# A change to a kernel

A Trainium2 kernel in raw Bass. Each change is traced through the code before it is run; then its result is given, and at the end why.

## The inputs

The reference program's inputs, by name, type and shape:

~~~text
x: float32 [128, 64, 1024]
itok_B_0_7: int32 [128]
itok_B_0_23: int32 [128]
itok_B_3_7: int32 [128]
itok_B_78_3631: int32 [128]
L0_cond_W: float32 [1024, 1024]
L0_cond_Wr: float32 [8, 1024]
L0_cond_A: float32 [8, 16, 1024]
L0_cond_B: float32 [8, 1024, 16]
L1_cond_W: float32 [1024, 1024]
L1_cond_b: float32 [1024]
L1_cond_lora_As: float32 [32, 1024, 16]
L1_cond_lora_Bs: float32 [32, 16, 1024]
L2_cond_weight: float32 [8, 1024, 1024]
L3_cond_log_dt: float32 [64]
L3_cond_C: float32 [64, 64, 2]
L3_cond_log_A_real: float32 [64, 64]
L3_cond_A_imag: float32 [64, 64]
L3_cond_D: float32 [64]
~~~

## The kernel

This version passes the check below. Parts that the changes do not touch are left out, as marked.

~~~python
from contextlib import ExitStack
import concourse.bass as bass
from concourse import mybir
ALU = mybir.AluOpType
ACT = mybir.ActivationFunctionType
AX = mybir.AxisListType
F32 = mybir.dt.float32
F32R = mybir.dt.float32r
I32 = mybir.dt.int32
U32 = mybir.dt.uint32
BF16 = mybir.dt.bfloat16
P = 128
BATCHES, STEPS, D = 128, 64, 1024
KB = D // P
# ... lines 15 to 18 left out
TOK = 512
TILES = BATCHES * STEPS // TOK
TB = TOK // STEPS
SUB = TOK // P
AW = (KB + 1) * RANK
HALF = 512
FW = EXPERTS0 + ER
# ... lines 26 to 31 left out
SLOTS = (BATCHES + EXPERTS2) // 2
PLACES = 2 * SLOTS
T_READ, T_WRITE, T_PAR, T_RANK, T_FREE = 0, 144, 288, 360, 432
T_EXPERT, T_COUNT, T_SLOTS = 440, 448, 449
T_WIDTH = 450
FULL = BATCHES // 2
NS = 64
QN, RN = 32, 32
HT = STEPS // TILES
KROW = 2304
QOFF = 1152
MID = D // 4
# ... lines 44 to 52 left out
def both(nc, name, shape, ctx):
    return (ctx.enter_context(nc.sbuf_tensor(name + "_hi", shape, F32R)),
            ctx.enter_context(nc.sbuf_tensor(name + "_lo", shape, F32R)))
# ... lines 56 to 60 left out
def scope(nc):
    ctx = ExitStack()
    def sb(name, shape, dt=F32):
        return ctx.enter_context(nc.sbuf_tensor(name, shape, dt))
    def ps(name, shape):
        return ctx.enter_context(nc.psum_tensor(name, shape, F32))
    def sem(name):
        return ctx.enter_context(nc.semaphore(name))
# ... lines 69 to 71 left out
ROWS = KB + 1
BLOCKS = PASSES * ROWS
AHEAD = 22
def layers01_phase(nc, keep, across, io):
    ctx, sb, ps, sem = scope(nc)
    with ctx:
# ... lines 78 to 99 left out
        h1_hi, h1_lo = both(nc, "h1", [P, TOK], ctx)
# ... lines 101 to 112 left out
        lg = sb("lg", [P, 3, SUB, 8])
        top = sb("top", [P, SUB, 8])
# ... lines 115 to 120 stand in the diff
        whole = scratch[:, 0:3 * HT * QN].rearrange("p (i h q) -> p i h q", i=3, h=HT)
        acoef = turns[:, 1]
        kout = decay[0:QN, 0]
# ... lines 124 to 140 left out
        before = early("before", [P, P])
# ... lines 142 to 149 left out
        own_low = early("own_low", [P, TB])
# ... lines 151 to 166 left out
        aim = early("aim", [P, STEPS])
        cre = early("cre", [P, STEPS])
# ... lines 169 to 175 stand in the diff
        q_raw = [m_raw[0], m_raw[1], x_raw[1]]
        p_out = [ps(f"p_out{i}", [P, TOK]) for i in range(4)]
# ... lines 178 to 200 left out
        consts_ready = sem("consts_ready")
# ... lines 202 to 236 left out
        h1_product = sem("h1_product")
        h1_hi_ready = sem("h1_hi_ready")
        g_ready = sem("g_ready")
        h1_ready = sem("h1_ready")
# ... lines 241 to 264 left out
        with nc.Block() as block:
            @block.sync
            def _(sp):
# ... lines 268 to 328 left out
                for g in range(1, BLOCKS - 3):
# ... lines 330 to 344 left out
                    if g in (12, 13):
                        half = g - 12
# ... lines 347 to 366 left out
                first = sp.value_load(keep["tbl"][0:1, T_EXPERT:T_EXPERT + 1], min_val=0, max_val=EXPERTS2 - 1)
# ... lines 368 to 371 left out
            def _(pool):
                n = [0]
                def step(ins):
                    n[0] += 1
                    ins.then_inc(pool_step, 1)
                    pool.wait_ge(pool_step, n[0])
                ident = keep["ident"]
                def diag_s(g):
                    m = g % ROWS
                    if m < KB:
                        pool.wait_ge(s_loaded[g % 3], 16 * (g // 3 + 1))
                        blk = s_raw[g % 3][:, m, :]
                        pool.tensor_tensor(blk, blk, ident[:], ALU.add).then_inc(s_diag, 1)
                def diag_q(r):
                    if on_diagonal(r):
# ... lines 387 to 389 left out
                        pool.tensor_tensor(blk, blk, ident[:], ALU.add).then_inc(q_diag, 1)
# ... lines 391 to 411 stand in the diff
                                       channel_multiplier=1, compare_op=ALU.is_equal, fill=0.0))
                    step(pool.affine_select(out=before[:], in_=ones[:], pattern=[[1, P]], base=0,
                                       channel_multiplier=-1, compare_op=ALU.is_gt, fill=0.0))
# ... lines 415 to 428 stand in the diff
                diag_s(0)
                small_constants()
                diag_s(1)
                pool.sem_inc(pa_ready, 3)
                def split_pa(t, first=False, halves=range(2)):
                    for half in halves:
                        batches = TB if first else TB // 2 * (half + 1)
                        pool.wait_ge(pa_loaded, t * (TB * 16) + 16 * batches)
# ... lines 437 to 453 left out
                def split_b(t):
# ... lines 455 to 457 left out
                    for half in range(2):
                        rows = slice(half * P // 2, (half + 1) * P // 2)
# ... lines 460 to 463 left out
                def store_k(t):
# ... lines 465 to 467 left out
                    first = QOFF + P - 1
# ... lines 469 to 591 left out
            def _(dve):
# ... lines 593 to 612 left out
                def step(ins, signal=table_step):
                    counts[signal] = counts.get(signal, 0) + 1
                    ins.then_inc(signal, 1)
                    dve.wait_ge(signal, counts[signal])
# ... lines 617 to 672 left out
                def slot_entries():
# ... lines 674 to 682 left out
                    dve.sem_inc(tables_done, 1)
                def gate_biases():
                    step(dve.tensor_scalar(keep["adapter"][:], adp_i[:], 0, ADAPTERS - 1, ALU.max, ALU.min),
                         adapter_ready)
                    step(dve.tensor_copy(keep["length"][:], len_i[:]))
                    step(dve.tensor_scalar(keep["dskip"][:], keep["dskip"][:], 1.0, None, ALU.add))
                    step(dve.tensor_copy(lang[:], lang_i[:]))
# ... lines 690 to 696 stand in the diff
                def rates():
                    step(dve.tensor_scalar(sk[:, T0, :], ldt[:], 1.4426950408889634, None, ALU.mult))
                    step(dve.tensor_scalar(sk[:, T1, :], sk[:, T0, :], ROUND, ROUND, ALU.add, ALU.subtract))
# ... lines 700 to 775 left out
                def take_tokens(t):
# ... lines 777 to 787 left out
                    dve.wait_ge(tok_taken, t * (2 * SUB) + 2 * SUB + 4)
# ... lines 789 to 791 left out
                    dve.wait_ge(dve_step, t * GATE_STEPS + n)
# ... lines 793 to 799 stand in the diff
                        gate_step(t, 2 * s + 2, dve.max(top[:, s, :], lg[:, 1, s, :]))
                        dve.sem_inc(dve_passed, 1)
                        gate_step(t, 2 * s + 3, dve.max_index(topi[:, s, :], top[:, s, :], lg[:, 1, s, :]))
                    dve.tensor_tensor(wt[:, 0, :], top[:, :, 1], top[:, :, 0], ALU.subtract).then_inc(gap_ready, 1)
# ... lines 804 to 826 left out
                def parts(product, hi, lo, product_ready, hi_ready, ready, t):
# ... lines 828 to 831 left out
                    dve.tensor_tensor(lo, scratch, hi, ALU.subtract).then_inc(ready, 1)
# ... lines 833 to 839 left out
                def ranks1(t):
                    dve.wait_ge(ranks_done, t + 2)
# ... lines 842 to 848 stand in the diff
                        others = slice((1 - half) * P // 2, (2 - half) * P // 2)
                        dve.wait_ge(b_hi_ready, t * 2 + half + 1)
                        dve.tensor_tensor(b_both[others, half, :], w_raw[rows, :], b_both[rows, half, :], ALU.subtract
                                          ).then_inc(b_ready, 1)
                DRE, UF, CR, CI = range(4)
# ... lines 854 to 886 stand in the diff
                    dve.wait_ge(k_parts, t * 6 + 6)
                    dve.tensor_tensor(qcoef, acoef[:, :, 0:QUARTERS], acoef[:, :, QN - QUARTERS:QN], ALU.add
                                      ).then_inc(k_coefs, 1)
                def k_take(t):
                    dve.wait_ge(k_done, t + 1)
                    dve.tensor_copy(kout, p_gt[0:QN, 0:HT * RN].rearrange(
                        "q (h r) -> q h r", r=RN)).then_inc(k_copied, 1)
                    dve.tensor_copy(qout, p_gt[QN:QN + QUARTERS, 0:HT * RN].rearrange(
                        "q (h r) -> q h r", r=RN)).then_inc(k_copied, 1)
# ... lines 896 to 957 left out
            def _(pe):
# ... lines 959 to 1045 left out
                def tile(t, par, ahead=True):
                    x_hi, x_lo = x_parts[par]
                    for o in range(KB):
# ... lines 1049 to 1060 left out
                        cols = slice(first, first + P)
# ... lines 1062 to 1101 left out
XS = 4
def layers23_phase(nc, keep, across, io):
    ctx, sb, ps, sem = scope(nc)
    with ctx:
# ... lines 1106 to 1109 left out
        w_raw = sb("w2_raw", [P, 4, D])
        x_sb = raw_under(nc, "x3_sb", [P, XS, D])
        x_raw = sb("x2_raw", [P, 2, 2, KB, STEPS])
# ... lines 1113 to 1121 stand in the diff
            size = 4
            for n in shape[1:]:
                size *= n
            room[0] += size
            assert room[0] <= w_end
# ... lines 1127 to 1133 stand in the diff
        v_raw = after_weights("v_raw", [P, MID])
        d_raw = after_weights("d_raw", [P, MID])
        d_parts = [both_after(f"d{i}", [P, 2, P]) for i in range(2)]
# ... lines 1137 to 1144 stand in the diff
        w_loaded = [sem(f"w2_loaded{i}") for i in range(4)]
        w_diag = sem("w2_diag")
        w_hi_ready = sem("w2_hi_ready")
        w_chunk = sem("w2_chunk")
        x_loaded = [sem(f"x2_loaded{i}") for i in range(2)]
# ... lines 1150 to 1160 stand in the diff
            return engine.value_load(tbl[0:1, T_SLOTS:T_SLOTS + 1], min_val=FULL, max_val=SLOTS)
        t_loaded = [sem(f"t_loaded{i}") for i in range(2)]
# ... lines 1163 to 1168 stand in the diff
        v_taken = sem("v_taken")
        d_taken = sem("d_taken")
        d_hi_ready = sem("d_hi_ready")
        d_ready = sem("d_ready")
        pool_passed3 = sem("pool_passed3")
        dve_passed = sem("dve_passed3")
        mid_done = sem("mid_done")
        mid_copied = sem("mid_copied")
        y_done = sem("y_done")
# ... lines 1178 to 1181 left out
        iota_ready = sem("iota_ready")
        mask_ready = sem("mask_ready")
        q_strips = bass.AP(tensor=io["kpad"].tensor, offset=QOFF + P, ap=[[KROW, STEPS], [1, P], [1, QSTRIP]])
        def q_cols(first):
            return slice(TSTRIP + first - P, TSTRIP + first - P + MID)
        with nc.Block() as block:
            @block.sync
            def _(sp):
# ... lines 1190 to 1197 left out
                def load_channel(h, slot):
                    sp.wait_ge(straight, h + 1)
                    sp.dma_start(x_sb[:, slot, :],
                                 io["x3"][0:BATCHES, bass.ds(h, 1), :].rearrange("b a c -> b (a c)")
                                 ).then_inc(x3_loaded[slot], 16)
                def load_t(h, par):
                    sp.wait_ge(t_ready, h + 1)
                    sp.dma_start(t_raw[par][:, 0:TSTRIP],
                                 io["toeplitz"][bass.ds(h, 1), :, 0:TSTRIP].rearrange("a p c -> p (a c)")
                                 ).then_inc(t_loaded[par], 16)
                    sp.dma_start(t_raw[par][:, TSTRIP:TQ],
                                 q_strips[bass.ds(h, 1)].rearrange("a p c -> p (a c)")
                                 ).then_inc(t_loaded[par], 16)
                with sp.Fori(0, FULL // 2 + 1) as i:
# ... lines 1212 to 1225 stand in the diff
                for n in range(XS):
                    if n + 1 < XS:
                        load_t(STEPS - XS + n + 1, (n + 1) % 2)
# ... lines 1229 to 1231 left out
            def _(pool):
                def expert(u, par):
# ... lines 1234 to 1243 left out
                    for k in range(KB):
# ... lines 1245 to 1249 left out
                        pool.sem_inc(pool_passed, 1)
# ... lines 1251 to 1253 left out
                        pool.tensor_tensor(w_lo[:, par, k, :], raw, w_hi[:, par, k, :], ALU.subtract
# ... lines 1255 to 1260 stand in the diff
                for k in range(KB):
# ... lines 1262 to 1264 left out
                with pool.If(count > 1):
                    expert(1, 1)
                with pool.Fori(1, EXPERTS2 // 2) as i:
# ... lines 1268 to 1275 stand in the diff
                    pool.sem_inc(pool_passed3, 1)
                    pool.tensor_scalar(t_parts[par][0][:], t_raw[par][:], 1.0, 0.0, ALU.mult, ALU.add).then_inc(t_hi_ready, 1)
# ... lines 1278 to 1284 stand in the diff
            def _(act):
                def x_hi(s, par, n):
                    act.wait_ge(x_loaded[par], n * 32)
                    act.wait_ge(slot_done, s)
                    act.copy(x_parts[par][0][:].rearrange("p k (b n) -> p b k n", b=2), x_raw[:, par]
                             ).then_inc(x_hi_ready, 1)
# ... lines 1291 to 1307 stand in the diff
                        act.copy(x_parts[0][0][:].rearrange("p k (b n) -> p b k n", b=2), x_raw[:, 0]
                                 ).then_inc(x_hi_ready, 1)
                    act.wait_ge(first_diag, k + 1)
                    act.copy(w_hi[:, 0, k, :], first_raw[k]).then_inc(first_hi, 1)
                with act.Fori(0, FULL // 2) as i:
                    x_hi(2 * i + 1, 1, i + 1)
                    take(2 * i, 0, i + 1)
# ... lines 1315 to 1330 stand in the diff
                    act.wait_ge(d_ready, h + 1)
                    act.copy(v_raw[:], p_u[:, MID:2 * MID]).then_inc(v_taken, 1)
                    act.copy(u_parts[par][0][:].rearrange("p k b -> p (k b)"), p_u[:]
                             ).then_inc(u_hi_ready, 1)
                def straighten(h, slot, n):
                    act.wait_ge(x3_loaded[slot], 16 * n)
                    act.wait_ge(out_stored[slot], 16 * n)
                    act.copy(out_sb[:, slot, :].rearrange("p (k c) -> p k c", c=P),
                             x_sb[:, slot, :].rearrange("p (k c) -> p k c", c=P)[:, :, ::-1]).then_inc(straight, 1)
                def d_hi(h, par):
                    act.wait_ge(d_taken, h + 1)
                    act.copy(d_parts[par][0][:].rearrange("p j b -> p (j b)"), d_raw[:]).then_inc(d_hi_ready, 1)
                def take_mid(h, par):
                    act.wait_ge(mid_done, h + 1)
                    act.wait_ge(out_ready, h * 2 + 2)
                    act.copy(mid[:, par, :], p_m[par][:, 0:MID]).then_inc(mid_copied, 1)
                def store(h, slot):
                    act.wait_ge(out_ready, h * 2 + 6)
                    act.dma_start(io["out"][:, bass.ds(h, 1), :].rearrange("b a c -> b (a c)"),
                                  out_sb[:, slot, :]).then_inc(out_stored[slot], 16)
                for n in range(XS):
# ... lines 1352 to 1363 stand in the diff
                        store(XS * i + n, n)
                        take_mid(XS * i + n + 1, 1 - n % 2)
                        straighten(XS * i + n + 2, (n + 2) % XS, i + 1 + (n + 2) // XS)
# ... lines 1367 to 1379 left out
            def _(dve):
                def x_lo(s, par):
                    dve.wait_ge(x_hi_ready, s + 1)
                    hi, lo = [part[:].rearrange("p k (b n) -> p b k n", b=2) for part in x_parts[par]]
# ... lines 1384 to 1390 stand in the diff
                for k in range(KB):
# ... lines 1392 to 1396 left out
                with dve.Fori(0, FULL // 2) as i:
                    x_lo(2 * i + 1, 1)
                    take(2 * i, 0, i + 1)
# ... lines 1400 to 1405 stand in the diff
                        if s >= FULL + 2:
                            x_lo(s, s % 2)
                        take(s, s % 2, s // 2 + 1)
                def u_lo(h, par):
                    dve.wait_ge(u_hi_ready, h + 1)
                    dve.wait_ge(v_taken, h + 1)
                    dve.tensor_tensor(d_raw[:], p_u[:, 0:MID], v_raw[:], ALU.subtract).then_inc(d_taken, 1)
                    dve.tensor_tensor(u_parts[par][1][:].rearrange("p k b -> p (k b)"), p_u[:],
                                      u_parts[par][0][:].rearrange("p k b -> p (k b)"), ALU.subtract
                                      ).then_inc(u_ready, 1)
                    dve.wait_ge(d_hi_ready, h + 1)
                    d_hi, d_lo = [part[:].rearrange("p j b -> p (j b)") for part in d_parts[par]]
                    dve.tensor_tensor(d_lo, d_raw[:], d_hi, ALU.subtract).then_inc(d_ready, 1)
                def finish(h, par, slot):
                    dve.wait_ge(mid_copied, h + 3)
                    dve.wait_ge(straight, h + XS + 1)
                    dve.wait_ge(y_done, h + 3)
                    third = p_y[par][:, 2 * MID:3 * MID]
                    fourth = p_y[par][:, 3 * MID:D]
                    dve.tensor_tensor(third, third, mid[:, par, :], ALU.add).then_inc(y_mixed, 1)
                    dve.tensor_tensor(fourth, fourth, mid[:, par, :], ALU.subtract).then_inc(y_mixed, 1)
                    keeps = mask[:].bitcast(U32)
                    dve.copy_predicated(out_sb[:, slot, 0:HALF], keeps[:, 0:HALF], p_y[par][:, 0:HALF]
                                        ).then_inc(out_ready, 1)
                    dve.wait_ge(y_mixed, h * 2 + 2)
                    dve.sem_inc(dve_passed, 1)
                    dve.copy_predicated(out_sb[:, slot, HALF:D], keeps[:, HALF:D], p_y[par][:, HALF:D]
                                        ).then_inc(out_ready, 1)
# ... lines 1434 to 1445 stand in the diff
                for n in range(XS):
                    h = STEPS - XS + n
# ... lines 1448 to 1451 left out
            def _(pe):
                def slot(s, par):
# ... lines 1454 to 1459 left out
                    for n in range(2):
                        out = p_out[par][:, n * HALF:(n + 1) * HALF]
                        cols = slice(n * HALF, (n + 1) * HALF)
                        for k in range(KB):
                            if n == 0:
                                pe.wait_ge(w_chunk, rank * KB + (k + 5))
                            hi = w_hi[:, bass.ds(wpar, 1), k, cols].rearrange("p a c -> p (a c)")
                            lo = w_lo[:, bass.ds(wpar, 1), k, cols].rearrange("p a c -> p (a c)")
# ... lines 1468 to 1474 stand in the diff
                    slot(2 * i, 0)
                    slot(2 * i + 1, 1)
                taken = slots_taken(pe)
# ... lines 1478 to 1480 left out
                def turn(h, slot, n):
                    pe.wait_ge(x3_loaded[slot], 16 * n)
                    pe.wait_ge(u_ready, h + 1)
                    for k in range(KB):
                        last = pe.transpose(p_u[:, k * P:(k + 1) * P],
                                            x_sb[:, slot, k * P:(k + 1) * P], keep["ident"][:])
                    last.then_inc(turned, 1)
                def convolve(h, par):
                    u_hi, u_lo = u_parts[par]
                    d_hi, d_lo = d_parts[par]
                    t_hi, t_lo = t_parts[par]
                    out = p_y[par]
                    pe.wait_ge(u_ready, h + 2)
                    pe.wait_ge(d_ready, h + 2)
                    pe.wait_ge(t_ready, h + 3)
                    pe.wait_ge(mid_copied, h + 1)
                    for w, t in ((d_hi, t_hi), (d_hi, t_lo), (d_lo, t_hi)):
                        for j in range(2):
                            last = pe.matmul(p_m[par][:, 0:MID], w[:, j, :],
                                             t[:, 2 * MID - j * P:3 * MID - j * P],
                                             start=(w is d_hi and t is t_hi and j == 0), stop=(w is d_lo and j == 1))
                    last.then_inc(mid_done, 1)
                    pe.wait_ge(out_ready, h * 2 + 2)
                    for half in range(2):
                        for k in range(KB // 2):
                            for w, t in ((u_hi, t_hi), (u_hi, t_lo), (u_lo, t_hi)):
                                pe.matmul(out[:, half * HALF + k * P:(half + 1) * HALF], w[:, half * KB // 2 + k, :],
                                          t[:, 0:HALF - k * P], start=(k == 0 and w is u_hi and t is t_hi),
                                          stop=(half == 0 and k == KB // 2 - 1 and w is u_lo))
                    for quarter, block, lag in ((3, 0, 2 * MID), (3, 1, 2 * MID - P), (2, 2, MID), (2, 3, MID - P)):
                        for w, t in ((u_hi, t_hi), (u_hi, t_lo), (u_lo, t_hi)):
# ... lines 1512 to 1519 stand in the diff
                for n in range(XS):
# ... lines 1521 to 1524 left out
def bass_cond_resid(nc, io):
    ctx = ExitStack()
    with ctx:
        def sb(name, shape, dt=F32):
            return ctx.enter_context(nc.sbuf_tensor(name, shape, dt))
        keep = {
# ... lines 1531 to 1546 stand in the diff
            "w2_loaded": [ctx.enter_context(nc.semaphore(f"first_w2_loaded{k}")) for k in range(KB)],
            "w2_raw": nc.alloc_sbuf_tensor_at("first_w2_raw", [P, KB, D], F32, offset=nc.sbuf_base),
# ... lines 1549 to 1582 left out
    io = {name: nc.dram_tensor(name + "_dram", value.shape, mybir.dt.from_np(value.dtype), kind="ExternalInput").ap()
          for name, value in arrays.items()}
# ... lines 1585 to 1587 left out
        io[name] = nc.dram_tensor(name + "_dram", shape, F32, kind="Internal").ap()
# ... lines 1589 to 1593 left out
~~~

## The check

Each version is built for the chip and then run in the instruction-level simulator with its race detector on. The run must end, and the outputs must be finite and agree with the reference within bounds. A version can fail by a data race, a semaphore race, a deadlock, NaN or inf, wrong values, a read of memory that it has not written, or a refusal by the build. The simulator fills memory that was never written with NaN and refuses most reads of bytes that still belong to an earlier tile.

## Change 1, to the kernel above

~~~diff
--- before.py
+++ after.py
@@ -115,6 +115,11 @@
         topi = sb("topi", [P, SUB, 8], U32)
         topf = sb("topf", [P, SUB, 2])
         wt = sb("wt", [P, 5, SUB])
+        own2 = sb("own2", [P, TB])
+        gate_bias = sb("gate_bias", [P, STEPS, 8], BF16)
+        co = sb("co", [P, 4, STEPS])
+        lq = sb("lq", [P, 2, QN])
+        off = sb("off", [P, 3])
         turns_by_row = sb("turns", [P, HT, 3, QN])
         turns = turns_by_row[:].rearrange("p h i q -> p i h q")
         decay = sb("decay", [P, 2, HT, QN])
@@ -169,7 +174,6 @@
         cim = early("cim", [P, STEPS])
         lar = early("lar", [P, STEPS])
         bits = early("bits", [P, STEPS], I32)
-        co = keep["co"]
         DT, AR, DIM, EM, T0, T1, MAG, SI, CO, NR, NI, IV, SH, T2, T3 = range(15)
         DRE, UF, CR, CI = range(4)
         q_parts = [m_parts[0], m_parts[1], x_parts[1]]
@@ -391,21 +395,21 @@
                 def small_constants():
                     pool.memset(zrow[:], 0.0).then_inc(zeros_ready, 1)
                     step(pool.memset(keep["zero"][:], 0.0))
-                    step(pool.memset(keep["off"][0:NS, 0:1], 0.25))
-                    step(pool.memset(keep["off"][NS:P, 0:1], 0.5))
-                    step(pool.memset(keep["off"][0:NS, 1:2], 0.25))
-                    step(pool.memset(keep["off"][NS:P, 1:2], 0.0))
-                    step(pool.memset(keep["off"][0:NS, 2:3], 0.5))
-                    step(pool.memset(keep["off"][NS:P, 2:3], 0.25))
+                    step(pool.memset(off[0:NS, 0:1], 0.25))
+                    step(pool.memset(off[NS:P, 0:1], 0.5))
+                    step(pool.memset(off[0:NS, 1:2], 0.25))
+                    step(pool.memset(off[NS:P, 1:2], 0.0))
+                    step(pool.memset(off[0:NS, 2:3], 0.5))
+                    step(pool.memset(off[NS:P, 2:3], 0.25))
                     step(pool.iota(iota_f[:], [[1, 144]], base=0, channel_multiplier=0,
                                    allow_small_or_imprecise_dtypes=True))
                     step(pool.iota(iota_p[:], [[0, 1]], base=0, channel_multiplier=1,
                                    allow_small_or_imprecise_dtypes=True))
                     step(pool.iota(keep["iota8"][:], [[1, 8]], base=0, channel_multiplier=0,
                                    allow_small_or_imprecise_dtypes=True))
-                    step(pool.iota(keep["lq"][:, 0, :], [[1, 32]], base=0, channel_multiplier=0,
+                    step(pool.iota(lq[:, 0, :], [[1, 32]], base=0, channel_multiplier=0,
                                    allow_small_or_imprecise_dtypes=True))
-                    step(pool.iota(keep["lq"][:, 1, :], [[RN, 32]], base=0, channel_multiplier=0,
+                    step(pool.iota(lq[:, 1, :], [[RN, 32]], base=0, channel_multiplier=0,
                                    allow_small_or_imprecise_dtypes=True))
                 def wide_constants():
                     step(pool.affine_select(out=keep["anti"][:], in_=ones[:], pattern=[[1, P]], base=1 - P,
@@ -415,14 +419,14 @@
                     step(pool.affine_select(out=tri[:], in_=ones[:, 0:64].rearrange("p (a b) -> p a b", a=8),
                                        pattern=[[1, 8], [-1, 8]], base=0, channel_multiplier=0,
                                        compare_op=ALU.is_ge, fill=0.0))
-                    for first, own in ((0, own_low), (P // 2, keep["own2"])):
+                    for first, own in ((0, own_low), (P // 2, own2)):
                         step(pool.memset(own[:], 2.0))
                         halves = own[:].rearrange("p (a b) -> p a b", a=2)
                         step(pool.affine_select(out=halves, in_=halves, pattern=[[0, 2], [-RANK, TB // 2]], base=-first,
                                                 channel_multiplier=1, compare_op=ALU.is_ge, fill=0.0))
                         step(pool.affine_select(out=halves, in_=halves, pattern=[[0, 2], [RANK, TB // 2]],
                                                 base=RANK + first, channel_multiplier=-1, compare_op=ALU.is_gt, fill=0.0))
-                    pool.tensor_tensor(keep["own2"][:], keep["own2"][:], own_low[:], ALU.add).then_inc(consts_ready, 1)
+                    pool.tensor_tensor(own2[:], own2[:], own_low[:], ALU.add).then_inc(consts_ready, 1)
                 step(pool.memset(ones[:], 1.0))
                 step(pool.affine_select(out=keep["ident"][:], in_=ones[:], pattern=[[-1, P]], base=0,
                                         channel_multiplier=1, compare_op=ALU.is_equal, fill=0.0))
@@ -690,7 +694,7 @@
                     lv = lang[:].rearrange("p (s two) -> p s two", two=2)
                     step(dve.tensor_copy(langs[0:STEPS, :], lv[0:STEPS, :, 0]))
                     step(dve.tensor_copy(langs[STEPS:P, :], lv[STEPS:P, :, 1]))
-                    gb = keep["gate_bias"]
+                    gb = gate_bias
                     step(dve.tensor_tensor(gb[:], keep["iota8"][:, None, :].to_broadcast([P, STEPS, 8]),
                                            langs[:, :, None].to_broadcast([P, STEPS, 8]), ALU.is_equal))
                     step(dve.tensor_scalar(gb[:], gb[:], 5.0, None, ALU.mult))
@@ -793,7 +797,7 @@
                 wide_gates = [P, SUB, 8]
                 iota8 = keep["iota8"][:, None, :].to_broadcast(wide_gates)
                 def gate_tops(t):
-                    bias = keep["gate_bias"][:, bass.ds(t * SUB, SUB), :]
+                    bias = gate_bias[:, bass.ds(t * SUB, SUB), :]
                     gate_step(t, 1, dve.tensor_tensor(lg[:, 1], ranks0[:, :, 0:8], bias, ALU.add))
                     for s in range(SUB):
                         dve.sem_inc(dve_passed, 1)
@@ -842,7 +846,7 @@
                     dve.wait_ge(out_done, t * KB + KB)
                     parts(dve.tensor_tensor(scratch.rearrange("p (b n) -> p b n", b=TB),
                                             p_h1[:].rearrange("p (b n) -> p b n", b=TB),
-                                            keep["own2"][:, :, None].to_broadcast([P, TB, STEPS]), ALU.mult), h1_hi[:], h1_lo[:], h1_product, h1_hi_ready, h1_ready, t)
+                                            own2[:, :, None].to_broadcast([P, TB, STEPS]), ALU.mult), h1_hi[:], h1_lo[:], h1_product, h1_hi_ready, h1_ready, t)
                 def b_lo(t):
                     for half in range(2):
                         rows = slice(half * P // 2, (half + 1) * P // 2)
@@ -854,33 +858,33 @@
                 K_STEPS = 9
                 wide = [P, HT, QN]
                 def k_angles(t):
-                    co = keep["co"][:, :, bass.ds(t * HT, HT)]
+                    of_rows = co[:, :, bass.ds(t * HT, HT)]
                     dve.wait_ge(k_free, t + 1)
                     for i, which in enumerate((0, 1, 1)):
-                        dve.tensor_tensor(turns[:, i], co[:, UF, :, None].to_broadcast(wide),
-                                          keep["lq"][:, which, None, :].to_broadcast(wide), ALU.mult
+                        dve.tensor_tensor(turns[:, i], of_rows[:, UF, :, None].to_broadcast(wide),
+                                          lq[:, which, None, :].to_broadcast(wide), ALU.mult
                                           ).then_inc(k_step, 1)
                     for i in range(2):
-                        dve.tensor_tensor(decay[:, i], co[:, DRE, :, None].to_broadcast(wide),
-                                          keep["lq"][:, i, None, :].to_broadcast(wide), ALU.mult
+                        dve.tensor_tensor(decay[:, i], of_rows[:, DRE, :, None].to_broadcast(wide),
+                                          lq[:, i, None, :].to_broadcast(wide), ALU.mult
                                           ).then_inc(k_step, 1)
                     dve.wait_ge(k_step, t * K_STEPS + 5)
                     for i in range(3):
-                        dve.tensor_scalar(turns[:, i], turns[:, i], keep["off"][:, i:i + 1], None, ALU.add
+                        dve.tensor_scalar(turns[:, i], turns[:, i], off[:, i:i + 1], None, ALU.add
                                           ).then_inc(k_step, 1)
                     dve.wait_ge(k_step, t * K_STEPS + 8)
                     dve.tensor_scalar(whole, turns[:], ROUND, ROUND, ALU.add, ALU.subtract).then_inc(k_step, 1)
                     dve.wait_ge(k_step, t * K_STEPS + K_STEPS)
                     dve.tensor_tensor(turns[:], turns[:], whole, ALU.subtract).then_inc(k_phases, 1)
                 def k_tables(t):
-                    co = keep["co"][:, :, bass.ds(t * HT, HT)]
+                    of_rows = co[:, :, bass.ds(t * HT, HT)]
                     dve.wait_ge(k_waves, 2 * t + 2)
                     for i in range(3):
                         dve.tensor_tensor(turns[:, i], turns[:, i], decay[:, min(i, 1)], ALU.mult
                                           ).then_inc(k_parts, 1)
                     dve.wait_ge(k_parts, t * 6 + 3)
                     for i, part in ((1, CR), (2, CI)):
-                        dve.tensor_tensor(turns[:, i], turns[:, i], co[:, part, :, None].to_broadcast(wide),
+                        dve.tensor_tensor(turns[:, i], turns[:, i], of_rows[:, part, :, None].to_broadcast(wide),
                                           ALU.mult).then_inc(k_parts, 1)
                     dve.wait_ge(k_parts, t * 6 + 5)
                     dve.tensor_tensor(acoef, turns[:, 1], turns[:, 2], ALU.add).then_inc(k_parts, 1)
@@ -1113,9 +1117,8 @@
         x_parts = [both(nc, f"x2_{i}", [P, KB, P], ctx) for i in range(2)]
         x3_out = sb("x3_out", [P, 2, D])
         TQ = TSTRIP + QSTRIP
-        t_raw = [sb("t_raw0", [P, TQ])]
+        t_raw = [sb(f"t_raw{i}", [P, TQ]) for i in range(2)]
         t_parts = [both(nc, "t0", [P, TQ], ctx)]
-        iota_l = sb("iota_l", [P, D])
         mask = sb("mask", [P, D])
         room = [w_start]
         def after_weights(name, shape, dt=F32):
@@ -1127,7 +1130,6 @@
             return nc.alloc_sbuf_tensor_at(name, shape, dt, offset=room[0] - size)
         def both_after(name, shape):
             return after_weights(name + "_hi", shape, F32R), after_weights(name + "_lo", shape, F32R)
-        t_raw.append(after_weights("t_raw1", [P, TQ]))
         t_parts.append(both_after("t1", [P, TQ]))
         out_sb = after_weights("out_sb", [P, XS, D])
         u_parts = [both_after(f"u{i}", [P, KB, P]) for i in range(2)]
@@ -1137,8 +1139,8 @@
         mid = after_weights("mid", [P, 2, MID])
         p_out = [ps(f"p_x3_{i}", [P, 2 * HALF]) for i in range(4)]
         p_u = p_out[2]
-        p_y = [p_out[3], p_out[0]]
-        p_m = [p_out[1][:, i * HALF:(i + 1) * HALF] for i in range(2)]
+        p_y = [p_out[3], p_out[1]]
+        p_m = [p_out[0][:, i * HALF:(i + 1) * HALF] for i in range(2)]
         first_loaded = across["w2_loaded"]
         first_diag = sem("first_diag")
         first_hi = sem("first_hi")
@@ -1150,11 +1152,12 @@
         x_hi_ready = sem("x2_hi_ready")
         x_ready = sem("x2_ready")
         pool_passed = sem("pool_passed2")
+        left_done = sem("left_done")
         slot_done = sem("slot_done")
         left_copied = sem("left_copied")
         right_copied = sem("right_copied")
-        stored = [sem(f"x3_stored{i}") for i in range(2)]
-        all_stored = sem("all_stored")
+        left_stored = [sem(f"x3_left_stored{i}") for i in range(2)]
+        right_stored = [sem(f"x3_right_stored{i}") for i in range(2)]
         tbl = keep["tbl"]
         first_raw = [across["w2_raw"][:, k, :] for k in range(KB)]
         def slots_taken(engine):
@@ -1163,6 +1166,10 @@
         x3_loaded = [sem(f"x3_loaded{i}") for i in range(XS)]
         t_hi_ready = sem("t_hi_ready")
         t_ready = sem("t_ready")
+        left_loaded = [sem(f"x3_left_loaded{i}") for i in range(2)]
+        left_turned = sem("left_turned")
+        left_hi_ready = sem("left_hi_ready")
+        left_ready = sem("left_ready")
         turned = sem("turned")
         u_hi_ready = sem("u_hi_ready")
         u_ready = sem("u_ready")
@@ -1212,14 +1219,30 @@
                     load(2 * i, 0)
                     load(2 * i + 1, 1)
                 load_t(0, 0)
+                load_t(1, 1)
                 taken = slots_taken(sp)
                 for s in range(FULL + 2, SLOTS):
                     with sp.If(taken > s):
                         load(s, s % 2)
-                sp.wait_ge(all_stored, 1)
-                load_channel(0, 0)
-                load_channel(1, 1)
-                with sp.Fori(0, STEPS // XS - 1) as i:
+                def wait_for_stores(stored):
+                    for n in range(2):
+                        sp.wait_ge(stored[n], 32 * (FULL // 2 + 1))
+                    for s in range(FULL, SLOTS):
+                        with sp.If(taken > s):
+                            sp.wait_ge(stored[s % 2], 32 * (s // 2 + 2))
+                def load_half(h, cols, loaded):
+                    sp.dma_start(x_sb[:, h, cols], io["x3"][0:BATCHES, h, cols]).then_inc(loaded, 16)
+                wait_for_stores(left_stored)
+                for h in range(2):
+                    load_half(h, slice(0, HALF), left_loaded[h])
+                wait_for_stores(right_stored)
+                for h in range(2):
+                    load_half(h, slice(HALF, D), x3_loaded[h])
+                for n in range(XS):
+                    if n > 0:
+                        load_t(n + 1, (n + 1) % 2)
+                    load_channel(n + 2, (n + 2) % XS)
+                with sp.Fori(1, STEPS // XS - 1) as i:
                     for n in range(XS):
                         load_t(XS * i + n + 1, (n + 1) % 2)
                         load_channel(XS * i + n + 2, (n + 2) % XS)
@@ -1255,6 +1278,8 @@
                                            ).then_inc(w_chunk, 1)
                         if k + 4 < KB:
                             load(k + 4)
+                pool.iota(mask[:], [[1, D]], base=0, channel_multiplier=0,
+                          allow_small_or_imprecise_dtypes=True).then_inc(iota_ready, 1)
                 pool.sem_inc(w_chunk, 4)
                 pool.sem_inc(t_ready, 2)
                 count = pool.value_load(tbl[0:1, T_COUNT:T_COUNT + 1], min_val=1, max_val=EXPERTS2)
@@ -1268,8 +1293,6 @@
                     for par in range(2):
                         with pool.If(count > 2 * i + par):
                             expert(2 * i + par, par)
-                pool.iota(iota_l[:], [[1, D]], base=0, channel_multiplier=0,
-                          allow_small_or_imprecise_dtypes=True).then_inc(iota_ready, 1)
                 def split(h, par, n):
                     pool.wait_ge(t_loaded[par], 32 * n)
                     pool.wait_ge(y_done, h + 1)
@@ -1278,7 +1301,10 @@
                     pool.wait_ge(t_hi_ready, h + 1)
                     pool.tensor_tensor(t_parts[par][1][:], t_raw[par][:], t_parts[par][0][:], ALU.subtract
                                        ).then_inc(t_ready, 1)
-                with pool.Fori(0, STEPS // 2) as i:
+                split(0, 0, 1)
+                pool.wait_ge(left_turned, 1)
+                split(1, 1, 1)
+                with pool.Fori(1, STEPS // 2) as i:
                     split(2 * i, 0, i + 1)
                     split(2 * i + 1, 1, i + 1)
             @block.scalar
@@ -1291,17 +1317,19 @@
                 def take(s, par, n):
                     a, b = [act.value_load(tbl[0:1, bass.ds(s * 2 + (T_WRITE + m), 1)], min_val=0,
                                            max_val=PLACES - 1) for m in range(2)]
-                    act.wait_ge(slot_done, s + 2)
-                    act.wait_ge(stored[par], n * 32)
+                    act.wait_ge(left_done, s + 2)
+                    act.wait_ge(left_stored[par], n * 32)
                     act.copy(x3_out[:, par, 0:HALF], p_out[par][:, 0:HALF]).then_inc(left_copied, 1)
-                    act.wait_ge(left_copied, s + 5)
-                    act.wait_ge(right_copied, s + 5)
-                    for m, batch in enumerate((a, b)):
-                        act.dma_start(io["x3"][bass.ds(batch, 1)].rearrange("a t c -> (a t) c"),
-                                      x3_out[m * STEPS:(m + 1) * STEPS, par, :]).then_inc(stored[par], 16)
+                    for copied, stored, cols in ((left_copied, left_stored, slice(0, HALF)),
+                                                 (right_copied, right_stored, slice(HALF, D))):
+                        act.wait_ge(copied, s + 5)
+                        for m, batch in enumerate((a, b)):
+                            act.dma_start(io["x3"][bass.ds(batch, 1), :, cols].rearrange("a t c -> (a t) c"),
+                                          x3_out[m * STEPS:(m + 1) * STEPS, par, cols]).then_inc(stored[par], 16)
                 act.sem_inc(left_copied, 4)
                 for n in range(2):
-                    act.sem_inc(stored[n], 32)
+                    act.sem_inc(left_stored[n], 32)
+                    act.sem_inc(right_stored[n], 32)
                 for k in range(KB):
                     if k == KB // 2:
                         act.wait_ge(x_loaded[0], 32)
@@ -1315,16 +1343,12 @@
                     x_hi(2 * i + 2, 0, i + 2)
                     take(2 * i + 1, 1, i + 1)
                 x_hi(FULL + 1, 1, FULL // 2 + 1)
-                for n in range(2):
-                    act.wait_ge(stored[n], 32 * (FULL // 2 + 1))
                 taken = slots_taken(act)
                 for s in range(FULL, SLOTS):
                     with act.If(taken > s):
                         if s >= FULL + 2:
                             x_hi(s, s % 2, s // 2 + 1)
                         take(s, s % 2, s // 2 + 1)
-                        act.wait_ge(stored[s % 2], 32 * (s // 2 + 2))
-                act.sem_inc(all_stored, 1)
                 def u_hi(h, par):
                     act.wait_ge(turned, h + 1)
                     act.wait_ge(y_done, h + 1)
@@ -1352,12 +1376,34 @@
                     act.sem_inc(out_stored[n], 16)
                 act.sem_inc(mid_copied, 2)
                 act.sem_inc(straight, XS)
-                for n in range(2):
-                    u_hi(n, n)
-                    d_hi(n, n)
-                    straighten(n, n, 1)
+                def left_hi(h):
+                    act.wait_ge(left_turned, h + 1)
+                    act.copy(u_parts[h][0][:, 0:KB // 2, :].rearrange("p k b -> p (k b)"), p_u[:, 0:HALF]
+                             ).then_inc(left_hi_ready, 1)
+                    act.wait_ge(d_ready, h + 1)
+                    act.copy(v_raw[:], p_u[:, MID:2 * MID]).then_inc(v_taken, 1)
+                def right_hi(h):
+                    act.wait_ge(turned, h + 1)
+                    act.copy(u_parts[h][0][:, KB // 2:KB, :].rearrange("p k b -> p (k b)"), p_u[:, HALF:D]
+                             ).then_inc(u_hi_ready, 1)
+                left_hi(0)
+                d_hi(0, 0)
+                left_hi(1)
                 take_mid(0, 0)
-                with act.Fori(0, STEPS // XS - 1) as i:
+                right_hi(0)
+                d_hi(1, 1)
+                act.wait_ge(left_loaded[0], 16)
+                straighten(0, 0, 1)
+                right_hi(1)
+                act.wait_ge(left_loaded[1], 16)
+                straighten(1, 1, 1)
+                for n in range(XS):
+                    u_hi(n + 2, n % 2)
+                    d_hi(n + 2, n % 2)
+                    store(n, n)
+                    take_mid(n + 1, 1 - n % 2)
+                    straighten(n + 2, (n + 2) % XS, 1 + (n + 2) // XS)
+                with act.Fori(1, STEPS // XS - 1) as i:
                     for n in range(XS):
                         u_hi(XS * i + n + 2, n % 2)
                         d_hi(XS * i + n + 2, n % 2)
@@ -1384,7 +1430,7 @@
                     dve.tensor_tensor(lo, x_raw[:, par], hi, ALU.subtract).then_inc(x_ready, 1)
                 def take(s, par, n):
                     dve.wait_ge(slot_done, s + 2)
-                    dve.wait_ge(stored[par], n * 32)
+                    dve.wait_ge(right_stored[par], n * 32)
                     dve.tensor_copy(x3_out[:, par, HALF:D], p_out[par][:, HALF:D]).then_inc(right_copied, 1)
                 dve.sem_inc(x_ready, 2)
                 dve.sem_inc(right_copied, 4)
@@ -1400,6 +1446,10 @@
                     x_lo(2 * i + 2, 0)
                     take(2 * i + 1, 1, i + 1)
                 x_lo(FULL + 1, 1)
+                dve.wait_ge(iota_ready, 1)
+                dve.tensor_scalar(mask[:], mask[:], keep["length"][:, 0:1], None, ALU.is_lt
+                                  ).then_inc(mask_ready, 1)
+                dve.wait_ge(mask_ready, 1)
                 taken = slots_taken(dve)
                 for s in range(FULL, SLOTS):
                     with dve.If(taken > s):
@@ -1434,12 +1484,31 @@
                 dve.sem_inc(u_ready, 1)
                 dve.sem_inc(d_ready, 1)
                 dve.sem_inc(out_ready, 4)
-                dve.wait_ge(iota_ready, 1)
-                dve.tensor_scalar(mask[:], iota_l[:], keep["length"][:, 0:1], None, ALU.is_lt
-                                  ).then_inc(mask_ready, 1)
-                dve.wait_ge(mask_ready, 1)
-                u_lo(0, 0)
-                with dve.Fori(0, STEPS // XS - 1) as i:
+                def left_lo(h):
+                    dve.wait_ge(left_hi_ready, h + 1)
+                    hi, lo = [part[:, 0:KB // 2, :].rearrange("p k b -> p (k b)") for part in u_parts[h]]
+                    dve.tensor_tensor(lo, p_u[:, 0:HALF], hi, ALU.subtract).then_inc(left_ready, 1)
+                    dve.wait_ge(v_taken, h + 1)
+                    dve.tensor_tensor(d_raw[:], p_u[:, 0:MID], v_raw[:], ALU.subtract).then_inc(d_taken, 1)
+                def d_lo(h):
+                    dve.wait_ge(d_hi_ready, h + 1)
+                    hi, lo = [part[:].rearrange("p j b -> p (j b)") for part in d_parts[h]]
+                    dve.tensor_tensor(lo, d_raw[:], hi, ALU.subtract).then_inc(d_ready, 1)
+                def right_lo(h):
+                    dve.wait_ge(u_hi_ready, h + 1)
+                    hi, lo = [part[:, KB // 2:KB, :].rearrange("p k b -> p (k b)") for part in u_parts[h]]
+                    dve.tensor_tensor(lo, p_u[:, HALF:D], hi, ALU.subtract).then_inc(u_ready, 1)
+                left_lo(0)
+                d_lo(0)
+                left_lo(1)
+                right_lo(0)
+                d_lo(1)
+                right_lo(1)
+                for n in range(XS):
+                    if n > 0:
+                        u_lo(n + 1, 1 - n % 2)
+                    finish(n, n % 2, n)
+                with dve.Fori(1, STEPS // XS - 1) as i:
                     for n in range(XS):
                         u_lo(XS * i + n + 1, 1 - n % 2)
                         finish(XS * i + n, n % 2, n)
@@ -1468,7 +1537,8 @@
                             pe.matmul(out, x_hi[:, k, :], hi, start=(k == 0), stop=False)
                             pe.matmul(out, x_hi[:, k, :], lo, start=False, stop=False)
                             last = pe.matmul(out, x_lo[:, k, :], hi, start=False, stop=(k == KB - 1))
-                    last.then_inc(slot_done, 1)
+                        last.then_inc(left_done if n == 0 else slot_done, 1)
+                pe.sem_inc(left_done, 1)
                 pe.sem_inc(slot_done, 1)
                 pe.sem_inc(y_done, 2)
                 with pe.Fori(0, FULL // 2) as i:
@@ -1512,8 +1582,70 @@
                             last = pe.matmul(out[:, quarter * MID:(quarter + 1) * MID], w[:, block, :],
                                              t[:, q_cols(lag)], start=False, stop=(block == 3 and w is u_lo))
                     last.then_inc(y_done, 1)
-                turn(0, 0, 1)
-                with pe.Fori(0, STEPS // XS - 1) as i:
+                def turn_half(h, half):
+                    for k in range(half * KB // 2, (half + 1) * KB // 2):
+                        last = pe.transpose(p_u[:, k * P:(k + 1) * P], x_sb[:, h, k * P:(k + 1) * P], keep["ident"][:])
+                    return last
+                def diagonal(h, half, start):
+                    u_hi, u_lo = u_parts[h]
+                    t_hi, t_lo = t_parts[h]
+                    def rows(w, t, start=False):
+                        for k in range(KB // 2):
+                            last = pe.matmul(p_y[h][:, half * HALF + k * P:(half + 1) * HALF],
+                                             w[:, half * KB // 2 + k, :], t[:, 0:HALF - k * P],
+                                             start=(start and k == 0), stop=(w is u_lo and k == KB // 2 - 1))
+                        return last
+                    rows(u_hi, t_hi, start)
+                    rows(u_hi, t_lo)
+                    if half == 0:
+                        pe.wait_ge(left_ready, h + 1)
+                    return rows(u_lo, t_hi)
+                def square(h):
+                    u_hi, u_lo = u_parts[h]
+                    t_hi, t_lo = t_parts[h]
+                    for quarter, block, lag in ((3, 0, 2 * MID), (3, 1, 2 * MID - P), (2, 2, MID), (2, 3, MID - P)):
+                        for w, t in ((u_hi, t_hi), (u_hi, t_lo), (u_lo, t_hi)):
+                            pe.matmul(p_y[h][:, quarter * MID:(quarter + 1) * MID], w[:, block, :], t[:, q_cols(lag)],
+                                      start=(block == 0 and w is u_hi and t is t_hi), stop=False)
+                def middle(h):
+                    d_hi, d_lo = d_parts[h]
+                    t_hi, t_lo = t_parts[h]
+                    pe.wait_ge(d_ready, h + 2)
+                    pe.wait_ge(mid_copied, h + 1)
+                    for w, t in ((d_hi, t_hi), (d_hi, t_lo), (d_lo, t_hi)):
+                        for j in range(2):
+                            last = pe.matmul(p_m[h][:, 0:MID], w[:, j, :],
+                                             t[:, 2 * MID - j * P:3 * MID - j * P],
+                                             start=(w is d_hi and t is t_hi and j == 0), stop=(w is d_lo and j == 1))
+                    last.then_inc(mid_done, 1)
+                pe.wait_ge(left_loaded[0], 16)
+                turn_half(0, 0).then_inc(left_turned, 1)
+                pe.wait_ge(left_hi_ready, 1)
+                pe.wait_ge(t_ready, 3)
+                diagonal(0, 0, True)
+                pe.wait_ge(left_loaded[1], 16)
+                pe.wait_ge(left_ready, 1)
+                pe.wait_ge(d_taken, 1)
+                turn_half(1, 0).then_inc(left_turned, 1)
+                square(0)
+                middle(0)
+                pe.wait_ge(x3_loaded[0], 16)
+                turn_half(0, 1).then_inc(turned, 1)
+                pe.wait_ge(left_hi_ready, 2)
+                pe.wait_ge(t_ready, 4)
+                diagonal(1, 0, True)
+                pe.wait_ge(u_ready, 2)
+                diagonal(0, 1, False).then_inc(y_done, 1)
+                pe.wait_ge(x3_loaded[1], 16)
+                turn_half(1, 1).then_inc(turned, 1)
+                square(1)
+                middle(1)
+                turn(2, 2, 1)
+                diagonal(1, 1, False).then_inc(y_done, 1)
+                for n in range(2, XS):
+                    turn(n + 1, (n + 1) % XS, 1 + (n + 1) // XS)
+                    convolve(n, n % 2)
+                with pe.Fori(1, STEPS // XS - 1) as i:
                     for n in range(XS):
                         turn(XS * i + n + 1, (n + 1) % XS, i + 1 + (n + 1) // XS)
                         convolve(XS * i + n, n % 2)
@@ -1531,16 +1663,11 @@
             "ident": sb("ident", [P, P]),
             "anti": sb("anti", [P, P]),
             "iota8": sb("iota8", [P, 8]),
-            "own2": sb("own2", [P, TB]),
-            "gate_bias": sb("gate_bias", [P, STEPS, 8], BF16),
             "b1": sb("b1", [P, KB]),
             "length": sb("length", [P, 1]),
             "zero": sb("zero", [P, 1]),
             "adapter": sb("adapter", [1, BATCHES], I32),
             "tbl": sb("tbl", [1, T_WIDTH], I32),
-            "co": sb("co", [P, 4, STEPS]),
-            "lq": sb("lq", [P, 2, QN]),
-            "off": sb("off", [P, 3]),
             "dskip": sb("dskip", [1, STEPS]),
         }
         across = {
~~~

### Trace

1. The diff, hunk by hunk.
- own2, gate_bias, co, lq and off move from `keep` to layers01. `co` becomes `of_rows` inside k_angles and k_tables.
- t_raw[1] leaves the overlay for its own SBUF. iota_l goes, and the iota lands in mask.
- p_y becomes [p_out[3], p_out[1]], and p_m becomes the two banks of p_out[0].
- left_done, left_stored and right_stored, left_loaded, left_turned, left_hi_ready and left_ready are added; stored and all_stored go.
- SP loads channels 0 and 1 by halves and peels one trip. Pool moves the iota and peels split. ACT, DVE and PE peel the first XS channels.

2. Space. The moved tensors hold 32 + 1024 + 1024 + 256 + 12 = 2348 bytes per partition. layers01 keeps the same sum. layers23 loses those and iota_l (4096) and gains TQ*4. The TSTRIP and QSTRIP values are left out. The overlay loses t_raw1, so `assert room[0] <= w_end` only eases. All printed uses of the five old keys are renamed, and `off`, `lq`, `own2` are written by Pool before use as before.

3. Slot phase. `last.then_inc(left_done if n == 0 else slot_done, 1)` fires after each bank. left_done starts at 1, so take(0) waits for 2, the first left group. ACT reads the left bank while PE writes the right bank, so no bank is shared. left_stored starts at 32. take(0) needs 32, and take(2) needs 64, which is slot 0's two DMAs. right_stored does the same for DVE. The copied counters start at 4 and are awaited at s + 5.

4. Does SP read x3 too early? The wait is 32*33 = 1056 per parity: 32 plus 32 slots of 32. Slot 64, if taken, gives 32*34, again matching. Both halves are awaited before their own loads. x_sb likely lies on w_raw, printed just above it. If that is w_raw, its 16 KiB are exactly the four slots. w_raw is last read before w_chunk, hence before left_done and the left store. The helper is not printed, so this rests on the names. load_channel(2, 2) comes after the right stores.

5. Early t_raw1 and mask. load_t(1, 1) waits for t_ready 2, which Pool supplies with `pool.sem_inc(t_ready, 2)`. Its memory is now separate. t_parts[1] overlays weights; split(1) waits for left_turned 1, a transpose after every slot matmul, and matmuls complete in program order. u_parts and d_parts are written only after that same transpose. The mask iota precedes iota_ready, and DVE waits for it before the in-place compare.

6. PE's first channels. turn_half(0,0) fills p_u's left bank, p_out[2], which the slots do not use. diagonal(0,0) needs left_hi_ready 1 and t_ready 3, and left_ready 1 before u_lo. turn_half(1,0) overwrites the left bank after left_ready 1 and d_taken 1; d_taken follows v_taken, so all three readers are finished. turn_half(0,1) goes to the right bank. turn_half(1,1) follows u_ready 2, which is right_lo(0). turn(2) follows u_ready 3, which is right_lo(1), and DVE had waited for v_taken 2 before it. That wait also covers diagonal(1,1)'s right-half operands.

7. Accumulation. square(0) starts on columns 768:1024 only. Does quarter 2 then add onto old slot data in p_y[1]? The Trainium skill's PSUM page says first_mm clears the bits of the whole 2 KiB bank for the quadrants written, so quarter 2's first matmul overwrites. Quarter 3's second block accumulates. diagonal(h,1,False) then adds over both quarters. Its stop is on the last u_lo row. The groups close.

8. Deadlock. ACT: left_hi(0), d_hi(0) needs d_taken 1 from left_lo(0); left_hi(1) needs d_ready 2 from d_lo(0). take_mid(0) needs mid_done 1, and middle(0) needs d_ready 2. right_hi(0) needs turned 1, issued after middle(0). d_hi(1) needs d_taken 2, from left_lo(1). right_hi(1) needs turned 2, after u_ready 2, which DVE gives before d_lo(1). middle(1) needs d_ready 3: initial 1 plus two. No cycle.

9. Handover. finish(0) needs mid_copied 3, straight 5 and y_done 3; all arrive, since `diagonal(0, 1, False).then_inc(y_done, 1)` makes 2 + 1. u_hi(2) needs turned 3, y_done 3 and d_ready 3. u_lo(2) needs u_hi_ready 3. store(0) needs out_ready 6 from finish(0), ahead of u_lo(2) on DVE. convolve(2) needs u_ready 4, d_ready 4, t_ready 5, mid_copied 3 and out_ready 6, all reachable. The loops resume at i = 1 with h = 4; SP has sent load_t up to 4 and channels up to 5. The last trip and tail keep their old indices. load_channel(4, 0) waits for straight 5, after straighten(0), which itself follows turned 1, so both transposes of slot 0 are past.

10. Bank sharing between readers. ACT's left_hi raises left_hi_ready on the hi copy and then runs `act.copy(v_raw[:], p_u[:, MID:2 * MID])`. DVE's left_lo waits only for left_hi_ready and reads `p_u[:, 0:HALF]`. Both read the left bank of p_u with nothing ordering them. In u_hi the v_raw copy precedes u_hi_ready, so the old code did not overlap them. The Trainium skill's PSUM page counts ScalarE read against VectorE read on one bank and quadrant as a collision on the chip. No byte is written by either, so as a data dependency it is harmless. Whether this detector reports two reads is not shown by the code.

11. Other banks. take_mid(0) reads p_out[0]'s left bank and middle(1) writes its right bank. middle(0) writes p_out[0] after d_ready 2, which both readers issue after their takes. diagonal(1,0) on p_out[1] follows left_hi_ready 2 and left_ready 1, from ACT and DVE past their takes. finish(0) works on p_out[3] while PE is on p_out[0], p_out[1] and p_u.

12. Counts, storage and values close. The riskiest new access is DVE's left-bank read beside ACT's v_raw copy. Against later writes it is closed by `pe.wait_ge(d_taken, 1)`; against the other read it stays open. The forecast is a pass, with a bank conflict report as the main alternative.

Verdict before the run: it passes the check (chance of passing: 60 in 100).

### Result

The version failed with a data race.

~~~text
PsumBankConflict: PSUM bank conflict (core 0): DVE READ(p_x3_2) and the earlier Activation READ(p_x3_2) both use PSUM bank 4, partitions 0-31, and nothing orders them: the earlier instruction is Activation instruction #907 and engine DVE is only synchronized with Activation instructions through #906.
Prior Instruction I-6508 : ACT TensorCopy wait:S[d_ready]>=1 out=[dt.float32@v_raw_5208_set:[[256, 128], [1, 256]]] in=[dt.float32@p_x3_2_set+256:[[1024, 128], [1, 256]]]  update:S[v_taken]++1
Current Instruction I-6863 : DVE TensorTensor wait:S[left_hi_ready]>=1 out=[dt.float32r@u0_lo_5205_set:[[1024, 128], [1, 512]]] in=[dt.float32@p_x3_2_set:[[1024, 128], [1, 512]], dt.float32r@u0_hi_5204_set:[[1024, 128], [1, 512]]] op=AluOpType.subtract  update:S[left_ready]++1
~~~

## Trying a fix

Step 10 found this pair. In PSUM bank 4, the prior I-6508 is ACT's v_raw copy, raising v_taken; the current I-6863 is `left_lo`'s first subtract, released by left_hi_ready alone. Moving the v_taken wait ahead of that subtract orders both reads, for h = 0 and 1.

~~~diff
--- before.py
+++ after.py
@@ -1488,6 +1488,6 @@
                     dve.wait_ge(left_hi_ready, h + 1)
                     hi, lo = [part[:, 0:KB // 2, :].rearrange("p k b -> p (k b)") for part in u_parts[h]]
+                    dve.wait_ge(v_taken, h + 1)
                     dve.tensor_tensor(lo, p_u[:, 0:HALF], hi, ALU.subtract).then_inc(left_ready, 1)
-                    dve.wait_ge(v_taken, h + 1)
                     dve.tensor_tensor(d_raw[:], p_u[:, 0:MID], v_raw[:], ALU.subtract).then_inc(d_taken, 1)
                 def d_lo(h):
~~~

Every left-bank read by DVE now follows v_taken h + 1, hence both ACT reads. No cycle appears: v_taken 1 needs the initial d_ready, and v_taken 2 needs left_turned 2 and d_ready 2, both supplied before left_lo(1) must finish. Counts and storage stay unchanged. The remaining risk is a fault hidden behind this first report, in the peeled channels, the left-out slot waits or the memory overlays. Chance of passing: 80 in 100.

The patched version passed the check.

The run confirms that the reported pair was the fault and that no other one stops the check; the patched version was not run on a chip. The patch cures it. It gives up only the overlap of `left_lo`'s first subtract with ACT's v_raw copy; the peeled channels stay. Another place would be `left_hi`: the v_raw copy ahead of the hi copy, so that `left_hi_ready` stands for both reads.

## Why change 1 failed

The deciding rule is in the Trainium skill's PSUM page: a ScalarE read and a VectorE read of one bank and quadrant collide, whether or not they touch the same bytes. That page reports error 1004 and mostly wrong data for overlapping reads, so a chip run whose reads overlap is harmed (not run).

Before the change, `u_hi` put the v_raw copy ahead of the hi copy, and `u_lo` waited for both `u_hi_ready` and `v_taken` before its first read of p_u.

The trace in hindsight. Step 10 reached the exact pair and left it open: "No byte is written by either, so as a data dependency it is harmless." The same step had just cited the rule that read against read collides, and the check lists a race detector. That the detector might pass over two reads had no support. Step 12 carried the open point into a forecast of a pass.

Step 11 has one false reason: "d_ready 2, which both readers issue after their takes". Only DVE raises d_ready, in `d_lo(0)`. ACT's take is ordered through `d_hi_ready`, raised by `d_hi(0, 0)` after ACT's slot takes. The conclusion stands. Step 6 miscounts with "all three readers": the left bank of p_u has four reads per channel, two copies in `left_hi` and two subtracts in `left_lo`. All four are past before `turn_half(1, 0)`, so that conclusion stands too. The sum of 2348 bytes and the counter values in steps 3, 4, 8 and 9 recount correctly.

To carry over. When a change moves PSUM reads on ScalarE or VectorE, or the semaphores between them, check that every two accesses by different engines to one bank and quadrant are ordered, in either direction. Two reads count as well, because they collide when they overlap, although neither writes a byte.
